# A change to a kernel

A Trainium2 kernel in Tile for eight cores. Each change is traced through the code before it is run; then its result is given, and at the end why.

## The reference

~~~python
import numpy as np
import jax
import jax.numpy as jnp
def _softmax(x, axis=-1):
    return jax.nn.softmax(x, axis=axis)
def _gelu(x):
    return jax.nn.gelu(x, approximate=True)
def _silu(x):
    return jax.nn.silu(x)
def _sigmoid(x):
    return jax.nn.sigmoid(x)
def _layernorm(x, axis=-1, eps=1e-05):
    m = jnp.mean(x, axis=axis, keepdims=True)
    v = jnp.var(x, axis=axis, keepdims=True)
    return (x - m) / jnp.sqrt(v + eps)
def _scatter_add(tgt, idx, src, axis=0):
    return tgt.at[idx].add(src)
def _segment_sum(src, seg, n):
    return jax.ops.segment_sum(src, seg, n)
kernel_name = 'mk_xattn_seq_d1_seqx_r4_28c815'
def setup_float32(seed: int=0):
    np.random.seed(seed)
    _w = jnp.asarray
    def _rec_inputs():
        import jax
        import jax.numpy as jnp
        _rk = jax.random.key(0)
        x = -0.0002928 + 1 * jax.random.normal(jax.random.fold_in(_rk, 1), (128, 128, 256), jnp.float32)
        _lenS = 128 - jax.random.randint(jax.random.fold_in(_rk, 7), (128,), 0, max(1, 128 // 4) + 1, jnp.int32)
        _lenS2 = 128 - jax.random.randint(jax.random.fold_in(_rk, 8), (128,), 0, max(1, 128 // 4) + 1, jnp.int32)
        _ctx_1024P = jax.random.normal(jax.random.fold_in(_rk, 11), (128, 16, 256), jnp.float32)
        _ctx_1024c = jax.random.dirichlet(jax.random.fold_in(_rk, 511), 0.3 * jnp.ones((16,), jnp.float32), (128, 128))
        _ctx_1024t = jnp.einsum('bsk,bkd->bsd', _ctx_1024c, _ctx_1024P)
        _ctx_1024t = _ctx_1024t * jax.lax.rsqrt(jnp.mean(jnp.square(_ctx_1024t)) + 1e-12) * 0.953939
        ctx_1024 = -1.39393e-06 + 0.999914 * (_ctx_1024t + 0.3 * jax.random.normal(jax.random.fold_in(_rk, 611), (128, 128, 256), jnp.float32))
        return (x, ctx_1024)
    x, ctx_1024 = _rec_inputs()
    def _L0_xattn_setup():
        import jax, jax.numpy as jnp
        import numpy as np
        D_MODEL = 256
        N_HEADS = 16
        D_K = D_MODEL // N_HEADS
        D_FF = 1024
        B, S = (2, 512)
        LN_EPS = 1e-05
        NEG_INF = -1e+30
        def layer_norm(x, g, b):
            mu = jnp.mean(x, axis=-1, keepdims=True)
            var = jnp.mean(jnp.square(x - mu), axis=-1, keepdims=True)
            return (x - mu) * jax.lax.rsqrt(var + LN_EPS) * g + b
        key = jax.random.key(0)
        ks = jax.random.split(key, 16)
        sd = 0.02
        inp = {'query': jax.random.normal(ks[0], (B, S, D_MODEL), jnp.float32), 'key': jax.random.normal(ks[1], (B, S, D_MODEL), jnp.float32), 'values': jax.random.normal(ks[2], (B, S, D_MODEL), jnp.float32), 'Wq': jax.random.normal(ks[3], (D_MODEL, D_MODEL), jnp.float32) * sd, 'bq': jnp.zeros((D_MODEL,), jnp.float32), 'Wk': jax.random.normal(ks[4], (D_MODEL, D_MODEL), jnp.float32) * sd, 'bk': jnp.zeros((D_MODEL,), jnp.float32), 'Wv': jax.random.normal(ks[5], (D_MODEL, D_MODEL), jnp.float32) * sd, 'bv': jnp.zeros((D_MODEL,), jnp.float32), 'Wo': jax.random.normal(ks[6], (D_MODEL, D_MODEL), jnp.float32) * sd, 'bo': jnp.zeros((D_MODEL,), jnp.float32), 'ln1_g': jnp.ones((D_MODEL,), jnp.float32), 'ln1_b': jnp.zeros((D_MODEL,), jnp.float32), 'W1': jax.random.normal(ks[7], (D_MODEL, D_FF), jnp.float32) * sd, 'b1': jnp.zeros((D_FF,), jnp.float32), 'W2': jax.random.normal(ks[8], (D_FF, D_MODEL), jnp.float32) * sd, 'b2': jnp.zeros((D_MODEL,), jnp.float32), 'ln2_g': jnp.ones((D_MODEL,), jnp.float32), 'ln2_b': jnp.zeros((D_MODEL,), jnp.float32), 'mask': 0}
        return inp
    _L0_xattn_all = _L0_xattn_setup()
    _L0_xattn_in = {k: v for k, v in _L0_xattn_all.items() if k in ('Wq', 'bq', 'Wk', 'bk', 'Wv', 'bv', 'Wo', 'bo', 'ln1_g', 'ln1_b', 'W1', 'b1', 'W2', 'b2', 'ln2_g', 'ln2_b')}
    del _L0_xattn_all
    return {'x': x, 'ctx_1024': ctx_1024, 'L0_xattn_Wq': _L0_xattn_in['Wq'], 'L0_xattn_bq': _L0_xattn_in['bq'], 'L0_xattn_Wk': _L0_xattn_in['Wk'], 'L0_xattn_bk': _L0_xattn_in['bk'], 'L0_xattn_Wv': _L0_xattn_in['Wv'], 'L0_xattn_bv': _L0_xattn_in['bv'], 'L0_xattn_Wo': _L0_xattn_in['Wo'], 'L0_xattn_bo': _L0_xattn_in['bo'], 'L0_xattn_ln1_g': _L0_xattn_in['ln1_g'], 'L0_xattn_ln1_b': _L0_xattn_in['ln1_b'], 'L0_xattn_W1': _L0_xattn_in['W1'], 'L0_xattn_b1': _L0_xattn_in['b1'], 'L0_xattn_W2': _L0_xattn_in['W2'], 'L0_xattn_b2': _L0_xattn_in['b2'], 'L0_xattn_ln2_g': _L0_xattn_in['ln2_g'], 'L0_xattn_ln2_b': _L0_xattn_in['ln2_b']}
def reference_float32(x, ctx_1024, L0_xattn_Wq, L0_xattn_bq, L0_xattn_Wk, L0_xattn_bk, L0_xattn_Wv, L0_xattn_bv, L0_xattn_Wo, L0_xattn_bo, L0_xattn_ln1_g, L0_xattn_ln1_b, L0_xattn_W1, L0_xattn_b1, L0_xattn_W2, L0_xattn_b2, L0_xattn_ln2_g, L0_xattn_ln2_b):
    import jax
    import jax.numpy as jnp
    def _L0_xattn_ref(query, key, values, Wq, bq, Wk, bk, Wv, bv, Wo, bo, ln1_g, ln1_b, W1, b1, W2, b2, ln2_g, ln2_b, mask):
        import jax, jax.numpy as jnp
        import numpy as np
        D_MODEL = 256
        N_HEADS = 16
        D_K = D_MODEL // N_HEADS
        D_FF = 1024
        B, S = (2, 512)
        LN_EPS = 1e-05
        NEG_INF = -1e+30
        def layer_norm(x, g, b):
            mu = jnp.mean(x, axis=-1, keepdims=True)
            var = jnp.mean(jnp.square(x - mu), axis=-1, keepdims=True)
            return (x - mu) * jax.lax.rsqrt(var + LN_EPS) * g + b
        b, s, d = query.shape
        q = (query @ Wq + bq).reshape(b, s, N_HEADS, D_K).transpose(0, 2, 1, 3)
        k = (key @ Wk + bk).reshape(b, s, N_HEADS, D_K).transpose(0, 2, 1, 3)
        v = (values @ Wv + bv).reshape(b, s, N_HEADS, D_K).transpose(0, 2, 1, 3)
        scores = jnp.einsum('bhqd,bhkd->bhqk', q, k) / jnp.sqrt(jnp.float32(D_K))
        i = jnp.arange(s)[:, None]
        j = jnp.arange(s)[None, :]
        allowed = j < i + mask
        scores = jnp.where(allowed, scores, NEG_INF)
        attn = jax.nn.softmax(scores, axis=-1)
        if mask == 0:
            attn = attn.at[:, :, 0, :].set(0.0)
        ctx = jnp.einsum('bhqk,bhkd->bhqd', attn, v)
        ctx = ctx.transpose(0, 2, 1, 3).reshape(b, s, d)
        attn_out = ctx @ Wo + bo
        x = layer_norm(query + attn_out, ln1_g, ln1_b)
        ffn = jax.nn.relu(x @ W1 + b1) @ W2 + b2
        out = layer_norm(x + ffn, ln2_g, ln2_b)
        return out
    x = _L0_xattn_ref(x, ctx_1024, ctx_1024, L0_xattn_Wq, L0_xattn_bq, L0_xattn_Wk, L0_xattn_bk, L0_xattn_Wv, L0_xattn_bv, L0_xattn_Wo, L0_xattn_bo, L0_xattn_ln1_g, L0_xattn_ln1_b, L0_xattn_W1, L0_xattn_b1, L0_xattn_W2, L0_xattn_b2, L0_xattn_ln2_g, L0_xattn_ln2_b, 0)
    return x
_drawn_inputs = setup_float32
def setup_float32(seed=0):
    import zlib
    import numpy as np
    out = dict(_drawn_inputs(seed))
    spreads = {'L0_xattn_bq': (0.0, 0.8),
     'L0_xattn_bk': (0.0, 0.8),
     'L0_xattn_bv': (0.0, 0.1),
     'L0_xattn_bo': (0.0, 0.1),
     'L0_xattn_ln1_g': (1.0, 0.2),
     'L0_xattn_ln1_b': (0.0, 0.1),
     'L0_xattn_b1': (0.0, 0.1),
     'L0_xattn_b2': (0.0, 0.1),
     'L0_xattn_ln2_g': (1.0, 0.2),
     'L0_xattn_ln2_b': (0.0, 0.1)}
    factors = {'L0_xattn_Wq': 8.0, 'L0_xattn_Wk': 8.0}
    for name, (base, spread) in spreads.items():
        noise = np.random.default_rng([zlib.crc32(name.encode()), seed]).standard_normal(out[name].shape)
        drawn = base * np.exp(spread * noise) if base else spread * noise
        out[name] = jnp.asarray(drawn.astype(out[name].dtype))
    for name, factor in factors.items():
        out[name] = (out[name] * factor).astype(out[name].dtype)
    return out
def setup_inputs():
    return {k: jnp.asarray(v).astype(jnp.bfloat16) for k, v in setup_float32(0).items()}
def reference(**inputs):
    out = reference_float32(**{k: v.astype(jnp.float32) for k, v in inputs.items()})
    return jax.tree.map(lambda v: v.astype(jnp.bfloat16), out)
~~~

## The kernel

This version passes the check below. Parts that the changes do not touch are left out, as marked.

~~~python
import numpy as np
import concourse.bass as bass
import concourse.tile as tile
from concourse import mybir
from concourse.libnrt import CoreAddress, get_dma_mask_from_physical, logical_to_physical_core_id
from concourse.masks import make_identity
F32 = mybir.dt.float32
BF = mybir.dt.bfloat16
I32 = mybir.dt.int32
ACT = mybir.ActivationFunctionType
AX = mybir.AxisListType
OP = mybir.AluOpType
ET = mybir.EngineType
EPS = 1e-5
P_ = "L0_xattn_"
NB = 16
PBLK = [(0, 2), (2, 2), (4, 4), (8, 4), (12, 4)]
FBLK = [(0, 4), (4, 3), (7, 3), (10, 2), (12, 2), (14, 1), (15, 1)]
PAIR1 = {b: (b // 2 * 2, 2) if b < 12 else (b, 1) for b in range(16)}
CHUNKS = [(0, 2), (2, 2), (4, 2), (6, 2), (8, 2), (10, 2), (12, 2), (14, 1), (15, 1)]
FLAGC = 6
SUM_LO, SUM_HI = 1e-25, 1e36
def input_shard_spec():
    return {}
def _peer(arm, rank):
    base = arm.logical - arm.logical % 8
    return CoreAddress.from_physical(logical_to_physical_core_id(base + rank, arm.node_id_4)), \
        logical_to_physical_core_id(base + rank, arm.node_id_4)
LOADS = dict(c0=2.65, wk=3.05, x0=3.4, wq=3.8, bq=4.15, wv=4.5, c1=4.9, x1=5.3, wo=5.7, prow=7.2, bob=7.6, c2=8.4, x2=9.2,
             w1=10.8, g1b=11.0, w2=12.6, b2r=13.0, c3=13.8, x3=14.6, g2b=14.8, b2b=15.0, c4=15.8, x4=16.6)
P_PRIO, P_PROJ, P_FFN, P_DVE_EVAC, P_DVE_POOL = 0.0315, 2.5, 0.5, 0.0542, 0.1788
OFF = dict(tp=-0.477, tpe=-0.477, k=-0.444, k2=-0.444, k3=-0.444, q=-0.915, q2=-0.915, v=-0.334, v2=-0.334, xb=1.790,
           S=-0.406, exp=0.847, msk=0.672, AV=0.859, n1=-1.968, n2=-1.968, n3=-1.968, ct=0.161, ct2=0.161, wo=-0.036,
           z=0.796, bs=-1.382, ba=-1.382, lv=-0.907, rs=-0.907, xh=0.112, x1=-0.263, x2=-0.263, r1=0.749, r2=0.749,
           f1=1.825, f1e=2.167, f2b=2.250, f2c=2.250, y=3.942, ybs=2.861, yba=2.861, yh=2.922, yg=5.591, ys=5.591)
class _Slot:
    def __init__(self, pool):
        self.pool, self.idx, self.users, self.tile = pool, None, [], None
    @property
    def tag(self):
        return f"{self.pool}{self.idx}"
class _Task:
    def __init__(self, name, eng, prio, fn, deps, slots):
        self.name, self.eng, self.prio, self.fn = name, eng, prio, fn
        self.deps = [d for d in deps if d is not None]
        self.slots = slots
        self.start = self.end = None
        self.on = None
class _Graph:
    LAT = 0.16
    SELF = {"pe": 0.0, "act": 0.14, "dve": 0.13, "pool": 0.11}
    def __init__(self, pools):
        self.tasks, self.free = [], {p: [0.0] * n for p, n in pools.items()}
    def slot(self, pool):
        return _Slot(pool)
    def add(self, name, eng, prio, fn, deps=(), slots=()):
        t = _Task(name, eng, prio + OFF.get(name, 0.0), fn, list(deps), list(slots))
        for s in t.slots:
            s.users.append(t)
        self.tasks.append(t)
        return t
    def at(self, time):
        t = _Task("load", {}, 0, None, [], [])
        t.start = t.end = time
        t.on = "dma"
        return t
    def run(self, cold=8.0):
        INF = float("inf")
        busy = {"pe": 0.0, "act": 0.0, "dve": 0.0, "pool": 0.0}
        wait, after, ready, order = {}, {}, [], []
        for t in self.tasks:
            pend = [d for d in t.deps if d.end is None]
            wait[t] = len(pend)
            for d in pend:
                after.setdefault(d, []).append(t)
            if not pend:
                ready.append(t)
        left = {}
        for t in self.tasks:
            for s in t.slots:
                left[s] = left.get(s, 0) + 1
        while ready:
            best = {}
            for t in ready:
                base, want = 0.0, None
                for s in t.slots:
                    if s.idx is None:
                        want = want or {}
                        want[s.pool] = want.get(s.pool, 0) + 1
                if want:
                    for p, n in want.items():
                        f = self.free[p]
                        m = min(f) if n == 1 else sorted(f)[n - 1]
                        base = max(base, m)
                    if base == INF:
                        continue
                for e in t.eng:
                    r = max(base, busy[e])
                    for d in t.deps:
                        x = d.end + (self.SELF[e] if d.on == e else self.LAT)
                        if x > r:
                            r = x
                    bias = 0.0
                    if e == "dve" and len(t.eng) > 1:
                        bias = P_DVE_POOL if "pool" in t.eng else P_DVE_EVAC
                    key = (r + P_PRIO * t.prio + bias, t.prio)
                    if e not in best or key < best[e][0]:
                        best[e] = (key, r + bias, r, t)
            assert best, "schedule stuck"
            e = min(best, key=lambda q: best[q][1])
            _, _, r, t = best[e]
            dur = t.eng[e] * (1.7 if e == "pe" and r < cold else 1.0)
            t.start, t.end, t.on = r, r + dur, e
            busy[e] = t.end
            for s in t.slots:
                if s.idx is None:
                    f = self.free[s.pool]
                    s.idx = f.index(min(f))
                    f[s.idx] = INF
                left[s] -= 1
                if left[s] == 0:
                    self.free[s.pool][s.idx] = max(u.end for u in s.users) + self.LAT
            ready.remove(t)
            order.append(t)
            for u in after.get(t, ()):
                wait[u] -= 1
                if wait[u] == 0:
                    ready.append(u)
        assert len(order) == len(self.tasks)
        return order
def kernel(tc, ins, outs):
    nc = tc.nc
    out = outs[0]
    x, c = ins["x"], ins["ctx_1024"]
    W = {k: ins[P_ + k] for k in ("Wq", "bq", "Wk", "bk", "Wv", "bv", "Wo", "bo", "ln1_g", "ln1_b",
                                  "W1", "b1", "W2", "b2", "ln2_g", "ln2_b")}
    from contextlib import ExitStack
    with ExitStack() as st:
        cons = st.enter_context(tc.sbuf_pool(name="cons", bufs=1))
        wk = st.enter_context(tc.sbuf_pool(name="wk", bufs=1))
        ps = st.enter_context(tc.psum_pool(name="ps", bufs=1))
        wq = cons.tile([128, 2, 256], BF, name="wq")
        wkk = cons.tile([128, 2, 256], BF, name="wkk")
        wv = cons.tile([128, 2, 256], BF, name="wv")
        wo = cons.tile([128, 2, 256], BF, name="wo")
        w1 = cons.tile([128, 2, 1024], BF, name="w1")
        w2 = cons.tile([128, 8, 256], BF, name="w2")
        xs = [cons.tile([128, n, 256], BF, name=f"xs{i}") for i, (s, n) in enumerate(PBLK)]
        cs = [cons.tile([128, n, 256], BF, name=f"cs{i}") for i, (s, n) in enumerate(PBLK)]
        prow = cons.tile([14, 128], BF, name="prow")
        bqr = cons.tile([2, 128], BF, name="bqr")
        bob = cons.tile([128, 256], BF, name="bob")
        g2b = cons.tile([128, 256], BF, name="g2b")
        b2b = cons.tile([128, 256], BF, name="b2b")
        g1b = cons.tile([128, 256], BF, name="g1b")
        b1b = cons.tile([128, 256], BF, name="b1b")
        b2r = cons.tile([128, 256], BF, name="b2r")
        def ldc(i):
            s, n = PBLK[i]
            nc.sync.dma_start(out=cs[i][:], in_=c[r0 + s:r0 + s + n].rearrange("b s d -> s b d"))
        def ldx(i):
            s, n = PBLK[i]
            nc.sync.dma_start(out=xs[i][:], in_=x[r0 + s:r0 + s + n].rearrange("b s d -> s b d"))
        def ldw(t, n):
            nc.sync.dma_start(out=t[:], in_=W[n].rearrange("(t p) n -> p t n", p=128))
        def ldb(t, n):
            nc.sync.dma_start(out=t[:], in_=W[n].rearrange("(o n) -> o n", o=1).broadcast_to([128, 256]))
# ... lines 168 to 196 left out
        ident = cons.tile([128, 128], BF, name="ident")
        make_identity(nc, ident[:])
        pidx = cons.tile([128, 1], I32, name="pidx")
        nc.gpsimd.iota(pidx[:], pattern=[[0, 1]], base=0, channel_multiplier=1)
        pbit = cons.tile([128, 1], I32, name="pbit")
        nc.vector.tensor_scalar(pbit[:], pidx[:], 16, None, OP.bitwise_and, OP.bypass)
        me = cons.tile([128, 1], F32, name="me")
        mo = cons.tile([128, 1], F32, name="mo")
        nc.vector.tensor_scalar(me[:], pbit[:], 0, None, OP.is_equal, OP.bypass)
        nc.vector.tensor_scalar(mo[:], pbit[:], 0, None, OP.not_equal, OP.bypass)
        onez = cons.tile([128, 128], BF, name="onez")
        nc.vector.memset(onez[:], 1.0)
        nc.vector.memset(onez[:, 0:1], 0.0)
        onec = cons.tile([128, 1], BF, name="onec")
        nc.vector.memset(onec[:], 1.0)
        rowm = cons.tile([128, 1], F32, name="rowm")
        nc.vector.tensor_scalar(rowm[:], pidx[:], 0, None, OP.not_equal, OP.bypass)
        epst = cons.tile([128, 1], F32, name="epst")
        nc.vector.memset(epst[:], EPS)
        vx = cons.tile([128, NB, 16, 17], BF, name="vx")
        nc.gpsimd.memset(vx[:, :, :, 16:17], 1.0)
        rsum = cons.tile([128, NB, 16], F32, name="rsum")
        pc = cons.tile([128, 14], F32, name="pc")
        pcb = cons.tile([128, 14], BF, name="pcb")
        bq = cons.tile([128, 2], F32, name="bq")
# ... lines 222 to 224 left out
        fb1 = cons.tile([128, 8], F32, name="fb1")
        cb = cons.tile([128, 256], BF, name="cb")
        bvl = cons.tile([128, 2, 128], BF, name="bvl")
        boz = cons.tile([128, 256], BF, name="boz")
        recv = [cons.tile([128, 7, n * 256 + (16 if i == FLAGC else 0)], BF, name=f"recv{i}")
                for i, (s, n) in enumerate(CHUNKS)]
        ysend = [cons.tile([128, n * 256 + (16 if i == FLAGC else 0)], BF, name=f"ysend{i}")
                 for i, (s, n) in enumerate(CHUNKS)]
        fo_ = CHUNKS[FLAGC][1] * 256
        nc.gpsimd.memset(recv[FLAGC][:, :, fo_:fo_ + 16], 0.0)
        nc.gpsimd.memset(ysend[FLAGC][:, fo_:fo_ + 16], 0.0)
        lo = cons.tile([128, 1], F32, name="lo")
        nc.vector.memset(lo[:], SUM_LO)
        nc.vector.memset(lo[0:1, :], 0.0)
        fl = cons.tile([128, 4], F32, name="fl")
        chunk_of = {b: (i, b - s) for i, (s, n) in enumerate(CHUNKS) for b in range(s, s + n)}
        pblk_of = {b: (i, b - s) for i, (s, n) in enumerate(PBLK) for b in range(s, s + n)}
        fblk_of = {b: (i, b - s) for i, (s, n) in enumerate(FBLK) for b in range(s, s + n)}
        cc = st.enter_context(tc.collective(replica_groups=[list(range(8))],
                                            shared_outs=[t[:] for t in recv], sems=len(CHUNKS)))
        gr = _Graph({"mm": 4, "s": 2, "e": 6, "cT": 2, "xT": 2, "ke": 3, "ko": 3, "q": 3, "kp": 2, "xb": 4, "xr": 8, "yb": 4, "cx": 3, "ct": 3,
                     "z": 5, "sm": 8, "xh": 4, "x1T": 4, "h": 2, "yh": 4})
        C = 1 / 1950.0
        def A_(n, ptr=0):
            return (n + 61) / 1200.0 + 0.094 * ptr
        def V_(n, ptr=0, x=1):
            return (n / x + 62) / 960.0 + 0.06 * ptr
        def mm(slot, shape, dt, name):
            slot.tile = ps.tile(shape, dt, name=name, tag=slot.tag)
            return slot.tile
        def sb(slot, shape, dt, name):
            if slot.tile is None:
                slot.tile = wk.tile(shape, dt, name=name, tag=slot.tag)
            return slot.tile
        VP = {"pool": 0.625, "dve": 0.21}
        def vp(e):
            return nc.gpsimd if e == "pool" else nc.vector
        def evac(eng, dst, src_):
            if eng == "act":
                nc.scalar.copy(dst, src_)
            else:
                nc.vector.tensor_copy(dst, src_)
        L = {n: gr.at(t) for n, t in LOADS.items()}
        m = gr.slot("mm")
        def f_pc(e, m=m):
            p = mm(m, [128, 32], BF, "pcp")
            nc.tensor.transpose(p[:, 0:14], prow[:], ident[0:14, 0:14])
        def f_pc2(e, m=m):
            nc.vector.tensor_copy(pc[:], m.tile[:, 0:14])
        def f_pc3(e, m=m):
            nc.vector.tensor_copy(pcb[:], m.tile[:, 0:14])
# ... lines 276 to 279 left out
        def f_bq(e, m=m):
            p = mm(m, [128, 32], BF, "bqp")
            nc.tensor.transpose(p[:, 0:2], bqr[:], ident[0:2, 0:2])
        def f_bq2(e, m=m):
            nc.vector.tensor_copy(bq[:], m.tile[:, 0:2])
        t = gr.add("bq", {"pe": 0.06}, -2.35, f_bq, [L["bq"]], [m])
        t_bq = gr.add("bq2", {"dve": 0.08}, -2.35, f_bq2, [t], [m])
        def f_bvl(e):
            for k in range(2):
                nc.vector.tensor_scalar(bvl[:, k, :], onez[:], bv[:, k:k + 1], None, OP.mult, OP.bypass)
        m = gr.slot("mm")
        def f_bo(e, m=m):
            p = mm(m, [128, 256], F32, "pbo")
            for k in range(2):
                nc.tensor.matmul(p[:], bvl[:, k, :], wo[:, k, :], start=k == 0, stop=k == 1)
        def f_bo2(e, m=m):
            nc.vector.tensor_tensor(boz[:], m.tile[:], bob[:], OP.add)
# ... lines 297 to 300 left out
        def f_fb(e, m=m):
            p = mm(m, [128, 8], F32, "pb1")
            lb = rows["ln1_b"]
            for f in range(8):
                for k in range(2):
                    nc.tensor.matmul(p[:, f:f + 1], w1[:, k, f * 128:(f + 1) * 128], pcb[:, lb + k:lb + k + 1],
                                     start=k == 0, stop=k == 1)
        def f_fb2(e, m=m):
            nc.vector.tensor_tensor(fb1[:], m.tile[:], fb1r, OP.add)
        def f_w1(e, k):
            en = nc.vector if e == "dve" else nc.gpsimd
            en.tensor_scalar(w1[:, k, :], w1[:, k, :], g1[:, k:k + 1], None, OP.mult, OP.bypass)
# ... lines 313 to 317 left out
        B = [dict() for _ in range(NB)]
        for i, (s0, n) in enumerate(PBLK):
            N = n * 128
            pr = s0 - P_PROJ
            S_ = {w: gr.slot(w) for w in ("cT", "xT", "ke", "ko", "q")}
# ... lines 323 to 327 left out
                    def f1(e, m=m, src_=src_, h=h, w=w):
                        p = mm(m, [128, 2, 256], BF, "tp")
                        for j in range(w):
                            for k in range(2):
                                nc.tensor.transpose(p[:, k, j * 128:(j + 1) * 128],
                                                    src_[:, h + j, k * 128:(k + 1) * 128], ident[:])
                    def f2(e, m=m, sl=S_[which], h=h, w=w, which=which):
                        d = sb(sl, [128, 2, 512], BF, which)
                        evac(e, d[:, :, h * 128:(h + w) * 128], m.tile[:, :, 0:w * 128])
# ... lines 337 to 341 left out
            for t_ in range(2):
                m = gr.slot("mm")
                def f1(e, m=m, t_=t_, sl=S_["cT"], N=N):
                    p = mm(m, [128, 512], F32, "pk")
                    for k in range(2):
                        nc.tensor.matmul(p[:, 0:N], wkk[:, k, t_ * 128:(t_ + 1) * 128], sl.tile[:, k, 0:N],
                                         start=k == 0, stop=k == 1)
                a = gr.add("k", {"pe": 2 * N * C}, pr + 0.1, f1, tr["cT"] + [L["wk"]], [m, S_["cT"]])
                kp = gr.slot("kp")
                def f2(e, m=m, kp=kp, N=N):
                    evac(e, sb(kp, [128, 512], BF, "kp")[:, 0:N], m.tile[:, 0:N])
                a = gr.add("k2", {"dve": V_(N), "act": A_(N)}, pr + 0.1, f2, [a], [m, kp])
                for nm, msk in (("ke", me), ("ko", mo)):
                    def f3(e, kp=kp, t_=t_, sl=S_[nm], N=N, nm=nm, msk=msk):
                        d = sb(sl, [128, 2, 512], BF, nm)
                        nc.vector.tensor_scalar(d[:, t_, 0:N], kp.tile[:, 0:N], msk[:], None, OP.mult, OP.bypass)
                    kd.append(gr.add("k3", {"dve": V_(N, 1, 4)}, pr + 0.1, f3, [a], [kp, S_[nm]]))
            for t_ in range(2):
                m = gr.slot("mm")
                def f1(e, m=m, t_=t_, sl=S_["xT"], N=N):
                    p = mm(m, [128, 512], F32, "pq")
                    for k in range(2):
                        nc.tensor.matmul(p[:, 0:N], wq[:, k, t_ * 128:(t_ + 1) * 128], sl.tile[:, k, 0:N],
                                         start=k == 0, stop=k == 1)
                def f2(e, m=m, t_=t_, sl=S_["q"], N=N):
                    d = sb(sl, [128, 2, 512], BF, "q")
                    if e == "act":
                        nc.scalar.activation(d[:, t_, 0:N], m.tile[:, 0:N], ACT.Identity, bias=bq[:, t_:t_ + 1])
                    else:
                        nc.vector.tensor_scalar(d[:, t_, 0:N], m.tile[:, 0:N], bq[:, t_:t_ + 1], None, OP.add,
                                                OP.bypass)
                a = gr.add("q", {"pe": 2 * N * C}, pr + 0.2, f1, tr["xT"] + [L["wq"]], [m, S_["xT"]])
                qd.append(gr.add("q2", {"dve": V_(N, 1), "act": A_(N, 1)}, pr + 0.2, f2, [a, t_bq], [m, S_["q"]]))
            for h in range(0, n, 2):
                w = min(2, n - h)
                m = gr.slot("mm")
                def f1(e, m=m, h=h, w=w, sl=S_["cT"]):
                    p = mm(m, [128, 2, 256], F32, "pv")
                    for j in range(w):
                        for k in range(2):
                            nc.tensor.matmul(p[:, j], sl.tile[:, k, (h + j) * 128:(h + j + 1) * 128], wv[:, k, :],
                                             start=k == 0, stop=k == 1)
                def f2(e, m=m, b0=s0 + h, w=w):
                    evac(e, vx[:, b0:b0 + w, :, 0:16], m.tile[:, 0:w].rearrange("p b (h e) -> p b h e", h=16))
                a = gr.add("v", {"pe": 512 * w * C}, s0 + h - 1.2, f1, tr["cT"] + [L["wv"]], [m, S_["cT"]])
# ... lines 387 to 389 left out
            for j in range(n):
                b = s0 + j
                xb = gr.slot("xb")
                def f(e, xb=xb, j=j, i=i):
                    vp(e).tensor_tensor(sb(xb, [128, 256], BF, "xb")[:], xs[i][:, j, :], boz[:], OP.add)
                B[b].update(kq=kd + qd, S=S_, xb=xb,
                            txb=gr.add("xb", dict(VP), b + 0.3, f, [t_boz, L[f"x{i}"]], [xb]))
        def rstd_tasks(sm, n, deps, q):
            def f_lv(e):
                v = sm.tile[:].rearrange("p (i c) -> p i c", c=32)
                nc.scalar.activation(v[:, 0:n, 24], v[:, 0:n, 23], ACT.Ln, bias=epst[:])
            def f_rs(e):
                v = sm.tile[:].rearrange("p (i c) -> p i c", c=32)
                nc.scalar.activation(v[:, 0:n, 25], v[:, 0:n, 24], ACT.Exp, scale=-0.5)
            t = gr.add("lv", {"act": 0.19}, q, f_lv, deps, [sm])
            return gr.add("rs", {"act": 0.095}, q, f_rs, [t], [sm])
# ... lines 406 to 411 left out
            def f_r1(e):
                vp(e).tensor_tensor(sb(xr, [128, 256], BF, "xr")[:], xh.tile[:], g1b[:], OP.mult)
            def f_r2(e):
                vp(e).tensor_tensor(xr.tile[:], xr.tile[:], cb[:], OP.add)
# ... lines 416 to 418 left out
        for b in range(NB):
# ... lines 420 to 424 left out
            def f_s(e, ss=ss, S_=d["S"], j=j):
                for hf in range(2):
                    p = mm(ss[hf], [128, 2, 512], F32, "s")
                for t_ in range(2):
                    for par in range(2):
                        kk = S_["ke"].tile if par == 0 else S_["ko"].tile
                        for rg in range(4):
                            nc.tensor.matmul(ss[rg // 2].tile[:, rg % 2, (t_ * 2 + par) * 128:(t_ * 2 + par + 1) * 128],
                                             kk[rg * 32:(rg + 1) * 32, t_, j * 128:(j + 1) * 128],
                                             S_["q"].tile[rg * 32:(rg + 1) * 32, t_, j * 128:(j + 1) * 128],
                                             start=True, stop=True, tile_position=(rg * 32, 0))
            ts = gr.add("S", {"pe": 0.39}, b, f_s, d["kq"], ss + [d["S"][w] for w in ("ke", "ko", "q")])
            for hf in range(2):
                s_, e_ = ss[hf], gr.slot("e")
                def f_e(e, s_=s_, e_=e_):
                    et = sb(e_, [128, 2, 512], BF, "e")
                    nc.scalar.activation(et[:], s_.tile[:], ACT.Exp, scale=0.25)
                def f_m(e, e_=e_):
                    v = e_.tile[:].rearrange("p a (h q) -> p (a h) q", q=128)
                    nc.gpsimd.affine_select(out=v, in_=v, pattern=[[0, 8], [1, 128]], compare_op=OP.is_ge, fill=0.0,
                                            base=-1, channel_multiplier=-1)
                def f_av(e, e_=e_, o=o, hf=hf, b=b):
                    if hf == 0:
                        mm(o, [128, 16, 17], F32, "o")
                    for t_ in range(2):
                        for r2 in range(2):
                            for par in range(2):
                                h = t_ * 8 + (hf * 2 + r2) * 2 + par
                                col = (t_ * 2 + par) * 128
                                nc.tensor.matmul(o.tile[:, h, :], e_.tile[:, r2, col:col + 128], vx[:, b, h, :],
                                                 start=True, stop=True)
                te = gr.add("exp", {"act": 0.905}, b + hf * 0.2, f_e, [ts], [s_, e_])
                tm = gr.add("msk", {"pool": 1.035}, b + hf * 0.2, f_m, [te], [e_])
                avs.append(gr.add("AV", {"pe": 0.20}, b + 0.5 + hf * 0.1, f_av, [tm, d["v"]] + avs, [e_, o]))
            cx, ct, z, sm, xh = (gr.slot(w) for w in ("cx", "ct", "z", "sm", "xh"))
            x1 = gr.slot("x1T") if fblk_of[b][1] == 0 else B[b - 1]["x1"]
            p0, pn = PAIR1[b]
            if b == p0:
                d["sm"] = sm
            else:
                sm = d["sm"] = B[p0]["sm"]
            d["x1"] = x1
            so = (b - p0) * 32
            zp, ctp, xtp = (gr.slot("mm") for _ in range(3))
            fo = fblk_of[b][1] * 128
            def f_n1(e, o=o, b=b):
                nc.vector.tensor_scalar(rsum[:, b, :].rearrange("p (h o) -> p h o", o=1), o.tile[:, :, 16:17], 1e-30,
                                        None, OP.max, OP.bypass)
            def f_n2(e, sm=sm, b=b, so=so):
                sb(sm, [128, 64], F32, "sm")
                nc.vector.reciprocal(sm.tile[:, so:so + 16], rsum[:, b, :])
            def f_n3(e, sm=sm, o=o, cx=cx, so=so):
                sb(cx, [128, 16, 16], BF, "cx")
                nc.vector.tensor_tensor(cx.tile[:], o.tile[:, :, 0:16],
                                        sm.tile[:, so:so + 16].rearrange("p (h o) -> p h o", o=1).broadcast_to([128, 16, 16]),
                                        OP.mult)
            def f_ct(e, cx=cx, ctp=ctp):
                p = mm(ctp, [128, 2, 128], BF, "ctp")
                cxf = cx.tile[:].rearrange("p h e -> p (h e)")
                for k in range(2):
                    nc.tensor.transpose(p[:, k, :], cxf[:, k * 128:(k + 1) * 128], ident[:])
            def f_ct2(e, ctp=ctp, ct=ct):
                evac(e, sb(ct, [128, 2, 128], BF, "ct")[:], ctp.tile[:])
            def f_wo(e, ct=ct, zp=zp):
                p = mm(zp, [128, 256], F32, "zp")
                for k in range(2):
                    nc.tensor.matmul(p[:], ct.tile[:, k, :], wo[:, k, :], start=k == 0, stop=k == 1)
            def f_z(e, zp=zp, z=z, xb=d["xb"]):
                nc.vector.tensor_tensor(sb(z, [128, 256], F32, "z")[:], zp.tile[:], xb.tile[:], OP.add)
            def f_bs(e, z=z, sm=sm, so=so):
                nc.vector.bn_stats(sm.tile[:, so + 16:so + 22], z.tile[:])
            def f_ba(e, sm=sm, so=so):
                nc.vector.bn_aggr(sm.tile[:, so + 22:so + 24], sm.tile[:, so + 16:so + 22])
            def f_xh(e, sm=sm, z=z, xh=xh, so=so):
                nc.vector.tensor_scalar(sb(xh, [128, 256], BF, "xh")[:], z.tile[:], sm.tile[:, so + 22:so + 23],
                                        sm.tile[:, so + 25:so + 26], OP.subtract, OP.mult)
            def f_x1(e, xh=xh, xtp=xtp):
                p = mm(xtp, [128, 2, 128], BF, "xtp")
                for k in range(2):
                    nc.tensor.transpose(p[:, k, :], xh.tile[:, k * 128:(k + 1) * 128], ident[:])
            def f_x2(e, xtp=xtp, x1=x1, fo=fo):
                evac(e, sb(x1, [128, 2, 512], BF, "x1T")[:, :, fo:fo + 128], xtp.tile[:])
# ... lines 507 to 522 left out
        def f_g1(e):
            nc.vector.tensor_reduce(fl[:, 0:1], rsum[:].rearrange("p b h -> p (b h)"), AX.X, OP.min)
        def f_g2(e):
            nc.vector.tensor_reduce(fl[:, 1:2], rsum[:].rearrange("p b h -> p (b h)"), AX.X, OP.max)
        def f_g3(e):
            nc.vector.tensor_scalar(fl[:, 2:3], fl[:, 0:1], lo[:], None, OP.is_lt, OP.bypass)
        def f_g4(e):
            nc.vector.scalar_tensor_tensor(ysend[FLAGC][:, fo_:fo_ + 1], fl[:, 1:2], SUM_HI, fl[:, 2:3], OP.is_gt, OP.add)
# ... lines 531 to 535 left out
        for i, (s0, n) in enumerate(FBLK):
            N = n * 128
# ... lines 538 to 541 left out
            for f in range(8):
                m = gr.slot("mm")
                def f1(e, m=m, f=f, x1=x1, N=N):
                    p = mm(m, [128, 512], F32, "pf")
                    for k in range(2):
                        nc.tensor.matmul(p[:, 0:N], w1[:, k, f * 128:(f + 1) * 128], x1.tile[:, k, 0:N],
                                         start=k == 0, stop=k == 1)
                def f2(e, m=m, f=f, hs=hs, N=N):
                    ho = sb(hs, [128, 8, 512], BF, "h")[:, f, 0:N]
                    if e == "act":
                        nc.scalar.activation(ho, m.tile[:, 0:N], ACT.Relu, bias=fb1[:, f:f + 1])
                    else:
                        nc.vector.tensor_scalar(ho, m.tile[:, 0:N], fb1[:, f:f + 1], 0.0, OP.add, OP.max)
                a = gr.add("f1", {"pe": 2 * N * C}, pr + f * 0.1, f1, xd + t_ffn, [m, x1])
                hd.append(gr.add("f1e", {"dve": V_(N, 1), "act": A_(N, 1)}, pr + f * 0.1, f2, [a], [m, hs]))
            for j0 in range(0, n, 2):
                w = min(2, n - j0)
                sm = gr.slot("sm")
                done = []
                q = pr + 1 + j0 * 0.5
                for j in range(j0, j0 + w):
                    b = s0 + j
                    y, yb = gr.slot("mm"), gr.slot("yb")
                    so = (j - j0) * 32
                    def f_b(e, f0, f1_, y=y, hs=hs, j=j):
                        if f0 == 0:
                            mm(y, [128, 256], F32, "py")
                        for f in range(f0, f1_):
                            nc.tensor.matmul(y.tile[:], hs.tile[:, f, j * 128:(j + 1) * 128], w2[:, f, :],
                                             start=f == 0, stop=f == 7)
                    def f_y(e, y=y, yb=yb, xr=B[b]["xr"]):
                        nc.vector.tensor_tensor(sb(yb, [128, 256], F32, "yb")[:], y.tile[:], xr.tile[:], OP.add)
                    def f_bs(e, yb=yb, sm=sm, so=so):
                        nc.vector.bn_stats(sb(sm, [128, 64], F32, "sm")[:, so + 16:so + 22], yb.tile[:])
                    def f_ba(e, sm=sm, so=so):
                        nc.vector.bn_aggr(sm.tile[:, so + 22:so + 24], sm.tile[:, so + 16:so + 22])
                    t = gr.add("f2b", {"pe": 1024 * C}, q, lambda e, f=f_b: f(e, 0, 4), [L["w2"]] + hd[:4], [y, hs])
                    t = gr.add("f2c", {"pe": 1024 * C}, q, lambda e, f=f_b: f(e, 4, 8), [t] + hd, [y, hs])
                    t = gr.add("y", {"dve": 0.335}, q + 0.3, f_y, [t, B[b]["t_xr"]], [y, yb, B[b]["xr"]])
                    t = gr.add("ybs", {"dve": 0.335}, q + 0.3, f_bs, [t], [yb, sm])
                    t = gr.add("yba", {"dve": 0.075}, q + 0.3, f_ba, [t], [sm])
                    done.append((b, yb, so, t))
                t = rstd_tasks(sm, w, [x_[3] for x_ in done], q + 0.3)
                for b, yb, so, _ in done:
                    yh, yg = gr.slot("yh"), gr.slot("yh")
                    ci, co = chunk_of[b]
                    def f_yh(e, sm=sm, yb=yb, yh=yh, so=so):
                        nc.vector.tensor_scalar(sb(yh, [128, 256], BF, "yh")[:], yb.tile[:], sm.tile[:, so + 22:so + 23],
                                                sm.tile[:, so + 25:so + 26], OP.subtract, OP.mult)
                    def f_yg(e, yh=yh, yg=yg):
                        vp(e).tensor_tensor(sb(yg, [128, 256], BF, "yh")[:], yh.tile[:], g2b[:], OP.mult)
                    def f_ys(e, yg=yg, ci=ci, co=co):
                        vp(e).tensor_tensor(ysend[ci][:, co * 256:(co + 1) * 256], yg.tile[:], b2b[:], OP.add)
                    u = gr.add("yh", {"dve": 0.325}, q + 0.4, f_yh, [t], [sm, yb, yh])
                    u = gr.add("yg", dict(VP), q + 0.5, f_yg, [u, L["g2b"]], [yh, yg])
                    u = gr.add("ys", dict(VP), q + 0.5, f_ys, [u, L["b2b"]], [yg])
                    u.chunk = ci
                    if ci == FLAGC:
                        u.deps.append(t_flag)
        def send(i):
            s, n = CHUNKS[i]
            for arm in tc.SwitchCoreId(engines=[ET.Pool, ET.SP], n=128):
                rank = arm.logical % 8
                tgt, tphys = _peer(arm, 0)
                if rank == 0:
# ... lines 607 to 609 left out
                    for r in range(1, 8):
                        _, ph = _peer(arm, r)
                        total += get_dma_mask_from_physical(ph, tphys).bit_count()
                    nc.sync.dma_start(out=out[s:s + n].rearrange("b s d -> s b d"), in_=ysend[i][:, 0:n * 256].rearrange("p (b d) -> p b d", b=n))
                    cc.wait_inc(cc.sems[i], total, acquire=[recv[i][:]])
                    for j in range(n):
                        nc.sync.dma_start(out=out.rearrange("(r b) s d -> s r b d", r=8)[:, 1:8, s + j, :],
                                          in_=recv[i][:, :, j * 256:(j + 1) * 256])
                else:
                    mask = get_dma_mask_from_physical(arm.pa.phys, tphys)
                    cc.remote_dma(recv[i][:, rank - 1, :], ysend[i][:],
                                  remote_sem=cc.sems[i], pid=tgt.pnc, routing_id=tgt.rid, dma_engine_mask=mask)
        with tc.manual_schedule(engines={ET.PE, ET.Activation, ET.DVE, ET.Pool}):
            left = [n for s, n in CHUNKS]
            for t in gr.run():
                t.fn(t.on)
                ci = getattr(t, "chunk", None)
                if ci is not None:
                    left[ci] -= 1
                    if left[ci] == 0:
                        send(ci)
        cf = cons.tile([128, 2], BF, name="cf")
        cfi = cons.tile([1, 1], I32, name="cfi")
        nc.vector.tensor_reduce(cf[:, 0:1], recv[FLAGC][:, :, fo_], AX.X, OP.max)
        nc.vector.tensor_tensor(cf[:, 1:2], cf[:, 0:1], ysend[FLAGC][:, fo_:fo_ + 1], OP.add)
        pfl = ps.tile([1, 1], F32, name="pfl", tag="mm0")
        nc.tensor.matmul(pfl[:], cf[:, 1:2], onec[:], start=True, stop=True)
        nc.vector.tensor_copy(cfi[:], pfl[:])
        bad = nc.values_load(cfi[:], min_val=0, max_val=256)
        def redo(i):
            def t_(shape, dt, name):
                return wk.tile(shape, dt, name="r" + name, tag="r" + name)
            def p_(shape, dt, name, tag):
                return ps.tile(shape, dt, name="r" + name, tag=tag)
# ... lines 644 to 646 left out
            def tpose(src_, name, tag):
                p = p_([128, 2, 128], BF, name + "p", tag)
                for k in range(2):
                    nc.tensor.transpose(p[:, k, :], src_[:, k * 128:(k + 1) * 128], ident[:])
                d = t_([128, 2, 128], BF, name)
                nc.vector.tensor_copy(d[:], p[:])
                return d
# ... lines 654 to 671 left out
            for tt in range(2):
                for par in range(2):
                    kk = ke if par == 0 else ko
                    for rg in range(4):
                        nc.tensor.matmul(sp[rg // 2][:, rg % 2, (tt * 2 + par) * 128:(tt * 2 + par + 1) * 128],
                                         q[rg * 32:(rg + 1) * 32, tt, :], kk[rg * 32:(rg + 1) * 32, tt, :],
                                         start=True, stop=True, tile_position=(rg * 32, 0))
            sc = wk.tile([128, 16, 128], F32, name="rsc", tag="h0")
            for h in range(2):
                nc.vector.tensor_copy(sc[:, h * 8:(h + 1) * 8, :].rearrange("p a k -> p (a k)"),
                                      sp[h][:].rearrange("p a k -> p (a k)"))
            nc.gpsimd.affine_select(out=sc[:], in_=sc[:], pattern=[[0, 16], [-1, 128]], compare_op=OP.is_ge, fill=-1e30,
                                    base=-1, channel_multiplier=1)
            mx, sm = t_([128, 16, 1], F32, "mx"), t_([128, 16, 1], F32, "sm")
            nc.vector.tensor_reduce(mx[:], sc[:], AX.X, OP.max)
            nc.vector.tensor_tensor(sc[:], sc[:], mx[:].broadcast_to([128, 16, 128]), OP.subtract)
            ppt = wk.tile([128, 2, 16, 128], BF, name="rpp", tag="h1")
            pe_, pT = ppt[:, 0], ppt[:, 1]
            nc.scalar.activation(pe_, sc[:], ACT.Exp, scale=0.25)
            nc.vector.tensor_reduce(sm[:], pe_, AX.X, OP.add)
            nc.vector.reciprocal(mx[:], sm[:])
            nc.vector.tensor_scalar(mx[:], mx[:], rowm[:], None, OP.mult, OP.bypass)
            nc.vector.tensor_tensor(pe_, pe_, mx[:].broadcast_to([128, 16, 128]), OP.mult)
            for h in range(2):
                p = p_([128, 8, 128], BF, f"pp{h}", f"mm{1 + h}")
                for a_ in range(8):
                    nc.tensor.transpose(p[:, a_, :], pe_[:, h * 8 + a_, :], ident[:])
                nc.vector.tensor_copy(pT[:, h * 8:(h + 1) * 8, :], p[:])
            o = p_([128, 256], F32, "o", "mm3")
# ... lines 701 to 713 left out
            def norm(dst):
                nc.vector.bn_stats(st_[:, 0:6], z[:])
                nc.vector.bn_aggr(st_[:, 6:8], st_[:, 0:6])
                nc.scalar.activation(st_[:, 8:9], st_[:, 7:8], ACT.Ln, bias=epst[:])
                nc.scalar.activation(st_[:, 9:10], st_[:, 8:9], ACT.Exp, scale=-0.5)
                nc.vector.tensor_scalar(dst, z[:], st_[:, 6:7], st_[:, 9:10], OP.subtract, OP.mult)
# ... lines 720 to 744 left out
~~~

## The check

Each version is built for the chip and then run in the instruction-level simulator with its race detector on. The run must end, and the outputs must be finite and agree with the reference within bounds. A version can fail by a data race, a semaphore race, a deadlock, NaN or inf, wrong values, a read of memory that it has not written, or a refusal by the build. The simulator fills memory that was never written with NaN and refuses most reads of bytes that still belong to an earlier tile. Tile gives a tile its slot at its first write; tiles of one tag take their slots in the order in which the code first writes them, while other ready work may be reordered; a deadlock over slots is found when the kernel is built.

## Change 1, to the kernel above

~~~diff
--- before.py
+++ after.py
@@ -18,8 +18,10 @@
 FBLK = [(0, 4), (4, 3), (7, 3), (10, 2), (12, 2), (14, 1), (15, 1)]
 PAIR1 = {b: (b // 2 * 2, 2) if b < 12 else (b, 1) for b in range(16)}
 CHUNKS = [(0, 2), (2, 2), (4, 2), (6, 2), (8, 2), (10, 2), (12, 2), (14, 1), (15, 1)]
+WARM = 5
 FLAGC = 6
-SUM_LO, SUM_HI = 1e-25, 1e36
+SHIFT = -16.0
+SUM_LO, SUM_HI = 1e-30, 1e36
 def input_shard_spec():
     return {}
 def _peer(arm, rank):
@@ -29,6 +31,7 @@
 LOADS = dict(c0=2.65, wk=3.05, x0=3.4, wq=3.8, bq=4.15, wv=4.5, c1=4.9, x1=5.3, wo=5.7, prow=7.2, bob=7.6, c2=8.4, x2=9.2,
              w1=10.8, g1b=11.0, w2=12.6, b2r=13.0, c3=13.8, x3=14.6, g2b=14.8, b2b=15.0, c4=15.8, x4=16.6)
 P_PRIO, P_PROJ, P_FFN, P_DVE_EVAC, P_DVE_POOL = 0.0315, 2.5, 0.5, 0.0542, 0.1788
+FIFO = ("xb", "x1T", "h", "ke", "ko", "q", "cT", "xT", "e", "z", "xr", "sm", "sy")
 OFF = dict(tp=-0.477, tpe=-0.477, k=-0.444, k2=-0.444, k3=-0.444, q=-0.915, q2=-0.915, v=-0.334, v2=-0.334, xb=1.790,
            S=-0.406, exp=0.847, msk=0.672, AV=0.859, n1=-1.968, n2=-1.968, n3=-1.968, ct=0.161, ct2=0.161, wo=-0.036,
            z=0.796, bs=-1.382, ba=-1.382, lv=-0.907, rs=-0.907, xh=0.112, x1=-0.263, x2=-0.263, r1=0.749, r2=0.749,
@@ -50,9 +53,12 @@
     LAT = 0.16
     SELF = {"pe": 0.0, "act": 0.14, "dve": 0.13, "pool": 0.11}
     def __init__(self, pools):
-        self.tasks, self.free = [], {p: [0.0] * n for p, n in pools.items()}
+        self.tasks, self.free, self.count = [], {p: [0.0] * n for p, n in pools.items()}, {}
     def slot(self, pool):
-        return _Slot(pool)
+        s = _Slot(pool)
+        s.seq = self.count.get(pool, 0)
+        self.count[pool] = s.seq + 1
+        return s
     def add(self, name, eng, prio, fn, deps=(), slots=()):
         t = _Task(name, eng, prio + OFF.get(name, 0.0), fn, list(deps), list(slots))
         for s in t.slots:
@@ -64,7 +70,7 @@
         t.start = t.end = time
         t.on = "dma"
         return t
-    def run(self, cold=8.0):
+    def run(self, cold=3.5):
         INF = float("inf")
         busy = {"pe": 0.0, "act": 0.0, "dve": 0.0, "pool": 0.0}
         wait, after, ready, order = {}, {}, [], []
@@ -75,7 +81,7 @@
                 after.setdefault(d, []).append(t)
             if not pend:
                 ready.append(t)
-        left = {}
+        left, taken = {}, {p: 0 for p in self.free}
         for t in self.tasks:
             for s in t.slots:
                 left[s] = left.get(s, 0) + 1
@@ -85,8 +91,13 @@
                 base, want = 0.0, None
                 for s in t.slots:
                     if s.idx is None:
+                        if s.pool in FIFO and s.seq != taken[s.pool]:
+                            base = INF
+                            break
                         want = want or {}
                         want[s.pool] = want.get(s.pool, 0) + 1
+                if base == INF:
+                    continue
                 if want:
                     for p, n in want.items():
                         f = self.free[p]
@@ -117,6 +128,7 @@
                     f = self.free[s.pool]
                     s.idx = f.index(min(f))
                     f[s.idx] = INF
+                    taken[s.pool] += 1
                 left[s] -= 1
                 if left[s] == 0:
                     self.free[s.pool][s.idx] = max(u.end for u in s.users) + self.LAT
@@ -211,6 +223,8 @@
         nc.vector.memset(onec[:], 1.0)
         rowm = cons.tile([128, 1], F32, name="rowm")
         nc.vector.tensor_scalar(rowm[:], pidx[:], 0, None, OP.not_equal, OP.bypass)
+        shift = cons.tile([128, 1], F32, name="shift")
+        nc.vector.memset(shift[:], SHIFT)
         epst = cons.tile([128, 1], F32, name="epst")
         nc.vector.memset(epst[:], EPS)
         vx = cons.tile([128, NB, 16, 17], BF, name="vx")
@@ -242,8 +256,10 @@
         fblk_of = {b: (i, b - s) for i, (s, n) in enumerate(FBLK) for b in range(s, s + n)}
         cc = st.enter_context(tc.collective(replica_groups=[list(range(8))],
                                             shared_outs=[t[:] for t in recv], sems=len(CHUNKS)))
+        warm = cons.tile([128, 512], BF, name="warm")
+        nc.vector.memset(warm[:], 0.0)
         gr = _Graph({"mm": 4, "s": 2, "e": 6, "cT": 2, "xT": 2, "ke": 3, "ko": 3, "q": 3, "kp": 2, "xb": 4, "xr": 8, "yb": 4, "cx": 3, "ct": 3,
-                     "z": 5, "sm": 8, "xh": 4, "x1T": 4, "h": 2, "yh": 4})
+                     "z": 5, "sm": 5, "sy": 4, "xh": 4, "x1T": 4, "h": 2, "yh": 4})
         C = 1 / 1950.0
         def A_(n, ptr=0):
             return (n + 61) / 1200.0 + 0.094 * ptr
@@ -438,7 +454,7 @@
                 s_, e_ = ss[hf], gr.slot("e")
                 def f_e(e, s_=s_, e_=e_):
                     et = sb(e_, [128, 2, 512], BF, "e")
-                    nc.scalar.activation(et[:], s_.tile[:], ACT.Exp, scale=0.25)
+                    nc.scalar.activation(et[:], s_.tile[:], ACT.Exp, bias=shift[:], scale=0.25)
                 def f_m(e, e_=e_):
                     v = e_.tile[:].rearrange("p a (h q) -> p (a h) q", q=128)
                     nc.gpsimd.affine_select(out=v, in_=v, pattern=[[0, 8], [1, 128]], compare_op=OP.is_ge, fill=0.0,
@@ -453,22 +469,19 @@
                                 col = (t_ * 2 + par) * 128
                                 nc.tensor.matmul(o.tile[:, h, :], e_.tile[:, r2, col:col + 128], vx[:, b, h, :],
                                                  start=True, stop=True)
-                te = gr.add("exp", {"act": 0.905}, b + hf * 0.2, f_e, [ts], [s_, e_])
+                te = gr.add("exp", {"act": 1.0}, b + hf * 0.2, f_e, [ts], [s_, e_])
                 tm = gr.add("msk", {"pool": 1.035}, b + hf * 0.2, f_m, [te], [e_])
                 avs.append(gr.add("AV", {"pe": 0.20}, b + 0.5 + hf * 0.1, f_av, [tm, d["v"]] + avs, [e_, o]))
-            cx, ct, z, sm, xh = (gr.slot(w) for w in ("cx", "ct", "z", "sm", "xh"))
+            cx, ct, z, xh = (gr.slot(w) for w in ("cx", "ct", "z", "xh"))
             x1 = gr.slot("x1T") if fblk_of[b][1] == 0 else B[b - 1]["x1"]
             p0, pn = PAIR1[b]
-            if b == p0:
-                d["sm"] = sm
-            else:
-                sm = d["sm"] = B[p0]["sm"]
+            sm = d["sm"] = gr.slot("sm") if b == p0 else B[p0]["sm"]
             d["x1"] = x1
             so = (b - p0) * 32
             zp, ctp, xtp = (gr.slot("mm") for _ in range(3))
             fo = fblk_of[b][1] * 128
             def f_n1(e, o=o, b=b):
-                nc.vector.tensor_scalar(rsum[:, b, :].rearrange("p (h o) -> p h o", o=1), o.tile[:, :, 16:17], 1e-30,
+                nc.vector.tensor_scalar(rsum[:, b, :].rearrange("p (h o) -> p h o", o=1), o.tile[:, :, 16:17], 1e-35,
                                         None, OP.max, OP.bypass)
             def f_n2(e, sm=sm, b=b, so=so):
                 sb(sm, [128, 64], F32, "sm")
@@ -556,7 +569,7 @@
                 hd.append(gr.add("f1e", {"dve": V_(N, 1), "act": A_(N, 1)}, pr + f * 0.1, f2, [a], [m, hs]))
             for j0 in range(0, n, 2):
                 w = min(2, n - j0)
-                sm = gr.slot("sm")
+                sm = gr.slot("sy")
                 done = []
                 q = pr + 1 + j0 * 0.5
                 for j in range(j0, j0 + w):
@@ -582,19 +595,33 @@
                     t = gr.add("yba", {"dve": 0.075}, q + 0.3, f_ba, [t], [sm])
                     done.append((b, yb, so, t))
                 t = rstd_tasks(sm, w, [x_[3] for x_ in done], q + 0.3)
+                if s0 + j0 == NB - 1:
+                    b, yb, so, tb = done[0]
+                    yt = gr.slot("z")
+                    ci, co = chunk_of[b]
+                    def f_l1(e, sm=sm, yb=yb, yt=yt):
+                        nc.vector.scalar_tensor_tensor(sb(yt, [128, 256], F32, "z")[:], yb.tile[:], sm.tile[:, 22:23],
+                                                       g2b[:], OP.subtract, OP.mult)
+                    def f_l2(e, sm=sm, yt=yt, ci=ci, co=co):
+                        nc.vector.scalar_tensor_tensor(ysend[ci][:, co * 256:(co + 1) * 256], yt.tile[:],
+                                                       sm.tile[:, 25:26], b2b[:], OP.mult, OP.add)
+                    u = gr.add("yl1", {"dve": 0.395}, q + 0.4, f_l1, [tb, L["g2b"]], [sm, yb, yt])
+                    u = gr.add("ys", {"dve": 0.395}, q + 0.5, f_l2, [u, t, L["b2b"]], [sm, yt])
+                    u.chunk = ci
+                    continue
                 for b, yb, so, _ in done:
-                    yh, yg = gr.slot("yh"), gr.slot("yh")
+                    yh = gr.slot("yh")
                     ci, co = chunk_of[b]
                     def f_yh(e, sm=sm, yb=yb, yh=yh, so=so):
                         nc.vector.tensor_scalar(sb(yh, [128, 256], BF, "yh")[:], yb.tile[:], sm.tile[:, so + 22:so + 23],
                                                 sm.tile[:, so + 25:so + 26], OP.subtract, OP.mult)
-                    def f_yg(e, yh=yh, yg=yg):
-                        vp(e).tensor_tensor(sb(yg, [128, 256], BF, "yh")[:], yh.tile[:], g2b[:], OP.mult)
-                    def f_ys(e, yg=yg, ci=ci, co=co):
-                        vp(e).tensor_tensor(ysend[ci][:, co * 256:(co + 1) * 256], yg.tile[:], b2b[:], OP.add)
+                    def f_yg(e, yh=yh):
+                        vp(e).tensor_tensor(yh.tile[:], yh.tile[:], g2b[:], OP.mult)
+                    def f_ys(e, yh=yh, ci=ci, co=co):
+                        vp(e).tensor_tensor(ysend[ci][:, co * 256:(co + 1) * 256], yh.tile[:], b2b[:], OP.add)
                     u = gr.add("yh", {"dve": 0.325}, q + 0.4, f_yh, [t], [sm, yb, yh])
-                    u = gr.add("yg", dict(VP), q + 0.5, f_yg, [u, L["g2b"]], [yh, yg])
-                    u = gr.add("ys", dict(VP), q + 0.5, f_ys, [u, L["b2b"]], [yg])
+                    u = gr.add("yg", dict(VP), q + 0.5, f_yg, [u, L["g2b"]], [yh])
+                    u = gr.add("ys", dict(VP), q + 0.5, f_ys, [u, L["b2b"]], [yh])
                     u.chunk = ci
                     if ci == FLAGC:
                         u.deps.append(t_flag)
@@ -620,6 +647,9 @@
                     cc.remote_dma(recv[i][:, rank - 1, :], ysend[i][:],
                                   remote_sem=cc.sems[i], pid=tgt.pnc, routing_id=tgt.rid, dma_engine_mask=mask)
         with tc.manual_schedule(engines={ET.PE, ET.Activation, ET.DVE, ET.Pool}):
+            pw = ps.tile([128, 512], F32, name="pw", tag="mm0")
+            for _ in range(WARM):
+                nc.tensor.matmul(pw[:], warm[:, 0:128], warm[:], start=True, stop=True)
             left = [n for s, n in CHUNKS]
             for t in gr.run():
                 t.fn(t.on)
~~~

### Trace

1. Hunks in order.
 - `WARM = 5`, `SHIFT = -16.0`, `SUM_LO` from 1e-25 to 1e-30.
 - `FIFO` names thirteen pools; `_Graph.slot` numbers slots; `run` blocks a task whose new slot in such a pool is not the next number; `cold` 8.0 to 3.5.
 - New cons tiles `shift` [128,1] F32 and `warm` [128,512] BF, both memset on DVE.
 - Pool `sm` 8 to 5, new pool `sy` of 4, so tags `sm0..4` and `sy0..3`.
 - `f_e` gets `bias=shift[:]`; the clamp in `f_n1` goes from 1e-30 to 1e-35.
 - `sm` is created only at `b == p0`; the FFN half takes `sy`.
 - For b = 15 a two-instruction ending `f_l1`, `f_l2`, with a `z` slot; elsewhere `yg` becomes in place on `yh`.
 - `pw` under tag `mm0`, five matmuls ahead of the graph.

2. Warm matmuls. `nc.tensor.matmul(pw[:], warm[:, 0:128], warm[:], start=True, stop=True)`: stationary 128 columns, moving 512, output 512 F32 = 2048 bytes, one bank. The operands are bf16 in SBUF and the output is in PSUM, as the Trainium skill requires for TensorE. `nc.vector.memset(warm[:], 0.0)` writes all 512 columns beforehand and is a tracked tile write, so the PE waits for it. Bank count: `mm0..3` take four, and `s0`, `s1` are [128,2,512] F32 = 4096 bytes, two banks each; the total is eight, and `pw` adds none.
 Does `pw` block `mm0`? `pw` has no reader after its fifth matmul. The first graph `mm` slot gets index 0 through `f.index(min(f))`, and its first write comes later in the code, from the PE. The old tile's only engine is the PE too, and matmuls run in program order. Leftover written-bits do not matter where the printed groups begin with `start=k == 0`. No cycle arises.

3. Shift and numbers. Softmax is unchanged by a common factor e^-16, since numerator and the ones column of `vx` carry it alike. Is there underflow? q and k have spread about 0.16*16 = 2.6, q plus a bias of 0.8; the scaled score has spread about 7. The row with one allowed key (row 1) is the worst: 16 blocks times 16 heads a core, so a low score of perhaps -35 gives e^-51, about 7e-23. That is far above 1e-30 and above bf16's smallest normal value. High scores near 60 give e^44, below 1e36.
 Row 0: the mask zeroes all entries, so `o` is 0 and the clamp makes the sum 1e-35. The reciprocal is 1e35, finite in F32, and 0 * 1e35 = 0. No NaN.

4. Guard. `f_g1` takes the minimum of `rsum`, `f_g3` compares it with `lo`. `lo` is 1e-30 except partition 0, where it is 0. A clamped value of 1e-35 is below 1e-30, so an underflowed row still raises the flag; on partition 0, 1e-35 < 0 is false. The clamp moved with the limit, and the order 1e-35 < 1e-30 holds. `shift` is F32 [128,1] and is written by `nc.vector.memset(shift[:], SHIFT)` before use; a per-partition pointer bias is legal for an ACTIVATE.

5. FIFO in the host schedule. Is some slot of a listed pool created but never taken, which would stop the count? The old code created an `sm` slot for each b and dropped it for odd b below 12; the new `gr.slot("sm") if b == p0` creates exactly the ones used: six pairs and four singles. `x1T` is created only at `fblk_of[b][1] == 0`. `z` has 16 from the block loop, numbers 0 to 15, and `yt` is number 16, created later and taken last. `sy` is one per pair of the FFN loop and first taken by `ybs`. `e` is two a block, taken by `exp`. `cT`, `xT`, `ke`, `ko`, `q` are one a `PBLK` entry. `xb` is one a b. The creation of `xr` and `h` is in omitted lines (finish1 among them), so it cannot be confirmed.

6. Can the order rule jam the slots? `assert best, "schedule stuck"` would fire at trace time. First trips: `xb` 0..3 are taken, `z` 0 takes `xb` 0, then `xb` 4 follows. `z` has five slots in b order, and `xb` is in the same order, so they agree. `sm` 0 is taken by `n2` of b = 0 and freed after both `xh` of pair 0; with five slots, pairs 0 to 4 may be open, and pair 5 waits for pair 0.
 A jam would need, say, four `zp` of later blocks holding all `mm` slots while an earlier `z` has none. `exp` goes in block order through `e`, and priorities grow with b, so four blocks would have to overtake one. Likewise `xh` (four slots) would need later blocks to hold all four before an earlier one reaches `x2`. Nothing printed makes such overtaking happen; it cannot be computed by hand, and remains a small risk.

7. `sm` and `sy` bytes. `f_n2` does `sb(sm, [128, 64], F32, "sm")` first, and `f_bs` of the FFN does the same under `sy`. `rstd_tasks` reads columns 23 and 24 of each half, written by `bn_aggr` and `Ln`. For a single block `v[:, 0:1, …]` keeps to the first 32. All are written before they are read.

8. The last block. `s0 + j0 == 15` holds for `(15, 1)` only (`(14, 1)` gives 14), so `so` is 0 and columns 22 and 25 are the mean and the reciprocal deviation. `f_l1` gives (yb - mean) * g2b; `f_l2` gives yt * rstd + b2b; that is the reference's form. `yl1` depends on `tb` (`yba`), `ys` on `u`, `t` (`rs`) and the load. Both are DVE, SBUF inputs start at partition 0, and pointer scalars are F32. `chunk_of[15]` is (8, 0); `u.chunk = ci` is set before `continue`, so `left[8]` goes from 1 to 0 and `send(8)` still follows. The skipped flag dependency concerns chunk 6 only.

9. `yh` in place. `yh.tile` is written by `f_yh`, rewritten elementwise by `f_yg`, read by `f_ys`, with dependencies in that order; the slot lists `[yh]` keep it until `ys`. The rounding to bf16 occurs where it did before. Tile orders a move from DVE to Pool.

10. Space. Growth is 1024 bytes for `warm`, 256 for one more small tile, and one small column. Printed tiles add to about 110 KB of constants (57.5 KB of it `recv`) and 90 KB of `wk`, against about 212,800 bytes; the rest of the tiles in `redo` are left out, so the full total cannot be formed. Some ten thousand bytes remain for them, and the growth is near 1.3 KB.

11. Weighing. Numbers, guard, bytes and dependencies close. The riskiest new access is `pw` on `mm0`, closed by its PE-only use in program order. The remaining risk is a stuck host schedule from the FIFO rule, with the smaller chance of a space refusal. The forecast is a pass.

Verdict before the run: it passes the check (chance of passing: 84 in 100).

### Result

The version passed the check.

## Why change 1 passed

A near version produced NaN or inf:

~~~text
concourse.bass_interp.WorkerFailure: Worker process crashed during simulation: 1 (exit code 1), 2 (exit code 1), 3 (exit code 1), 4 (exit code 1), 5 (exit code 1), 6 (exit code 1), 7 (exit code 1), 8 (exit code 1)
Worker 1 raised bass_rust.NonfiniteError: dt.float32@s_3708_set:[[1024, 128], [1, 1024]]_acted has 1 nonfinite elements, 0.000762939453125%
(The other workers' errors are in this exception's `raised`, and on stderr.)
~~~

From that version to this one (the hunks that bear on the fault; 11 others are left out):

~~~diff
--- before.py
+++ after.py
@@ -19,6 +19,8 @@
 PAIR1 = {b: (b // 2 * 2, 2) if b < 12 else (b, 1) for b in range(16)}
 CHUNKS = [(0, 2), (2, 2), (4, 2), (6, 2), (8, 2), (10, 2), (12, 2), (14, 1), (15, 1)]
+WARM = 5
 FLAGC = 6
-SUM_LO, SUM_HI = 1e-25, 1e36
+SHIFT = -16.0
+SUM_LO, SUM_HI = 1e-30, 1e36
 def input_shard_spec():
     return {}
@@ -212,4 +224,6 @@
         rowm = cons.tile([128, 1], F32, name="rowm")
         nc.vector.tensor_scalar(rowm[:], pidx[:], 0, None, OP.not_equal, OP.bypass)
+        shift = cons.tile([128, 1], F32, name="shift")
+        nc.vector.memset(shift[:], SHIFT)
         epst = cons.tile([128, 1], F32, name="epst")
         nc.vector.memset(epst[:], EPS)
@@ -439,5 +455,5 @@
                 def f_e(e, s_=s_, e_=e_):
                     et = sb(e_, [128, 2, 512], BF, "e")
-                    nc.scalar.activation(et[:], s_.tile[:], ACT.Exp, scale=0.5)
+                    nc.scalar.activation(et[:], s_.tile[:], ACT.Exp, bias=shift[:], scale=0.25)
                 def f_m(e, e_=e_):
                     v = e_.tile[:].rearrange("p a (h q) -> p (a h) q", q=128)
@@ -469,5 +482,5 @@
             fo = fblk_of[b][1] * 128
             def f_n1(e, o=o, b=b):
-                nc.vector.tensor_scalar(rsum[:, b, :].rearrange("p (h o) -> p h o", o=1), o.tile[:, :, 16:17], 1e-30,
+                nc.vector.tensor_scalar(rsum[:, b, :].rearrange("p (h o) -> p h o", o=1), o.tile[:, :, 16:17], 1e-35,
                                         None, OP.max, OP.bypass)
             def f_n2(e, sm=sm, b=b, so=so):
@@ -688,5 +718,5 @@
             ppt = wk.tile([128, 2, 16, 128], BF, name="rpp", tag="h1")
             pe_, pT = ppt[:, 0], ppt[:, 1]
-            nc.scalar.activation(pe_, sc[:], ACT.Exp, scale=0.5)
+            nc.scalar.activation(pe_, sc[:], ACT.Exp, scale=0.25)
             nc.vector.tensor_reduce(sm[:], pe_, AX.X, OP.add)
             nc.vector.reciprocal(mx[:], sm[:])
~~~

The softmax takes no row maximum before `ACT.Exp` in `f_e`, and `f_m` masks only afterwards, so every raw score, masked ones included, must exponentiate to a finite value. `ACT.Exp, bias=shift[:], scale=0.25` is the line that keeps this right. By the code, 0.25 is the reference's 1/sqrt(16), and -16 cancels between numerator and the ones column of `vx`.

The near version had `scale=0.5` and no bias. Its message names `s_3708_set` with 1024 columns, the `s` tile that `f_e` reads, after the activation. It reports 1 nonfinite element, and 1/131072 is the printed 0.000762939453125%. fp32 exp overflows near 88.7, so that score exceeded about 177, and 0.25 times it exceeds about 44. The passing line turns such a score into about e^28 or a little more, and overflows only above a score of about 419. The kernel before the change was protected by the same 0.25, without the shift (limit about 355). `SUM_HI` could not help the near version: the error stops the run at the exp.

On the low side the clamp 1e-35 stays below `SUM_LO` 1e-30, so an emptied row still raises the flag, and partition 0 is excused by `lo` = 0. The redo's `scale=0.25` matches, but that path subtracts a maximum, so its 0.5 is not the reported overflow.

On a chip. No chip run of this version is shown, and a pass in the simulator leaves that open.

The trace in hindsight. The forecast was right. Step 3 decided it: score spread about 7, highs near 60 giving e^44 after the shift, and row 0's finite 1e35 reciprocal. It speaks only of underflow and `SUM_HI`, not of exp's own limit on masked scores, but e^44 closes that as well.

Step 6 is false in "pair 5 waits for pair 0": `f.index(min(f))` takes whichever of the five `sm` slots is released first; FIFO fixes the order of taking, not of release.

Steps 5 and 6 rested on left-out lines (`xr`, `h`) and on a guess about overtaking. The pass settles that `assert best` did not fire and that space sufficed. Step 10's sums, about 110 KB, 57.5 KB and 90 KB, recount correctly.

To carry over. When a softmax without a row maximum changes its exp scale or bias, compare the largest raw score, masked ones included, with exp's fp32 limit, and check that the clamp stays below the guard's lower bound.
